# A change to a kernel

A Trainium2 kernel in raw Bass. Each change is traced through the code before it is run; then its result is given, and at the end why.

## The inputs

From the reference program:

~~~python
kernel_name = 'mk_conv_preact_d2_conv_nchw128_b36e5a'
~~~

The reference program's inputs, by name, type and shape:

~~~text
x: float32 [2, 128, 256, 256]
L0_conv_W_qkv: float32 [384, 128]
L0_conv_W_out: float32 [128, 128]
L0_conv_rel_height: float32 [23, 32]
L0_conv_rel_width: float32 [23, 32]
L1_conv_weight: float32 [128, 128, 3, 3]
L1_conv_bias: float32 [128]
~~~

## The kernel

This version passes the check below. Parts that the changes do not touch are left out, as marked.

~~~python
from contextlib import ExitStack
import concourse.bass as bass
from concourse import mybir
F32 = mybir.dt.float32
F16 = mybir.dt.float16
U32 = mybir.dt.uint32
ALU = mybir.AluOpType
ACT = mybir.ActivationFunctionType
AX = mybir.AxisListType
RMAX = bass.bass_isa.ReduceOp.max
B, C, H, W = 2, 128, 256, 256
HEADS, DH = 4, 32
WS, PAD = 8, 2
GROUP = C // 32
EPS = 1e-5
TILE, THRESHOLD = 32, 1e-6
PAR = 4
QS, KS = WS // 2, (WS + 2 * PAD) // 2
QN, KN = QS * QS, KS * KS
RN = QS + KS - 1
KR = KN + 2 * RN
ROWS = B * H
STRIPS = ROWS // WS
UNITS = 2 * STRIPS
UW = W // 2
NW = UW // WS
GW = 4
GROUPS = NW // GW
LC = UW + PAD
ZR = WS + 2 * PAD
PJ = (UW + 2 * PAD) // 2
PLANE = PJ * KS
QP = QS * UW // 2
KV = KS * (GW * QS + 2)
WK = KS * QS
PAIRS = 2 * GW
DSLOT = KV + WK
QB = C // 2
QBW = QB + 2 * QB * PAR * NW
CROWS = 8
CSTRIPS = ROWS // CROWS
CW = W + 2
TC = W // TILE
def view(t, p0, p1, off, dims):
    base = t[p0:p1, 0:1]
    return bass.AP(base.tensor, base.offset + off, [list(base.ap[0])] + [list(d) for d in dims])
def settled(eng, value):
    return value if isinstance(value, int) else eng.snap(value)
def need(eng, sem, value):
    if isinstance(value, int) and value <= 0:
        return
    eng.wait_ge(sem, value)
def conv_preact_program(nc, x_in, wqkv_in, wout_in, rel_in, wconv_in, bias_in, ident_in, gsum_in,
                        heads_in, shift_in, edge_in, x1_dram, out):
    with ExitStack() as ctx:
        def sb(name, cols, dt, stack=ctx):
            return stack.enter_context(nc.sbuf_tensor(f"sb_{name}", [128, cols], dt))
        wq_h, wq_l = sb("wq_h", 3 * C, F16), sb("wq_l", 3 * C, F16)
        wo_h, wo_l = sb("wo_h", C, F16), sb("wo_l", C, F16)
# ... lines 60 to 73 left out
        stats = sb("stats", UNITS * 2 * 6, F32)
# ... lines 75 to 79 left out
        tmax = sb("tmax", UNITS * 4, F32)
        tmin = sb("tmin", UNITS * 4, F32)
        def groupnorm_moments(phase):
            agg_done, sum_done, step_done, sqrt_done = (
                ctx.enter_context(nc.semaphore(f"{phase}_{n}")) for n in ("agg_done", "sum_done", "step_done", "sqrt_done"))
            with nc.psum_tensor(f"{phase}_ps", [128, 512], F32) as ps, nc.Block() as block:
                @block.vector
                def _(dve):
                    k = 0
                    def link(ins):
                        nonlocal k
                        k += 1
                        ins.then_inc(step_done, 1)
                        dve.wait_ge(step_done, k)
# ... lines 94 to 98 left out
                    link(dve.tensor_tensor(gn[0][:], mean, mean, ALU.mult))
                    dve.tensor_tensor(var, var, gn[0][:], ALU.add).then_inc(agg_done, 1)
                    dve.wait_ge(sum_done, 1)
                    link(dve.tensor_scalar(moments[:], ps[:, 0:2 * B], 1.0 / GROUP, None, ALU.mult))
                    gmean = view(moments, 0, 128, 0, [[2, B]])
# ... lines 104 to 125 left out
                def _(pe):
                    pe.wait_ge(agg_done, 1)
                    pe.matmul(ps[:, 0:2 * B], gsum[:], aggr[:], start=True, stop=True).then_inc(sum_done, 1)
                @block.scalar
                def _(act):
                    act.wait_ge(step_done, 8)
                    act.activation(gn[5][:], gn[3][:], ACT.Sqrt).then_inc(sqrt_done, 1)
        A_ROWS, A_RING = 16, 4
        A_TILES = ROWS // A_ROWS
        with ExitStack() as pa:
# ... lines 136 to 138 left out
            w_loaded = ctx.enter_context(nc.semaphore("w_loaded"))
            x_loaded = [ctx.enter_context(nc.semaphore(f"a_x_loaded{r}")) for r in range(A_RING)]
            x_used = ctx.enter_context(nc.semaphore("a_x_used"))
            max_done = ctx.enter_context(nc.semaphore("w_max_done"))
            all_done = ctx.enter_context(nc.semaphore("w_all_done"))
            w_step = ctx.enter_context(nc.semaphore("w_step"))
            w_hi = ctx.enter_context(nc.semaphore("w_hi"))
            w_norm = ctx.enter_context(nc.semaphore("w_norm"))
            SPANS = [(0, 3 * C + 2 * RN), (3 * C + 2 * RN, 4 * C + 2 * RN), (4 * C + 2 * RN, 13 * C + 2 * RN)]
            PARTS = [(0, 3 * C, wq_h, wq_l), (3 * C, 3 * C + 2 * RN, rel_h, rel_l),
                     (SPANS[1][0], SPANS[1][1], wo_h, wo_l), (SPANS[2][0], SPANS[2][1], wc_h, wc_l)]
            with nc.Block() as block:
                @block.sync
                def _(sp):
                    sp.dma_start(raw[:, 0:3 * C], wqkv_in).then_inc(w_loaded, 16)
                    sp.dma_start(raw[:, 3 * C:3 * C + 2 * RN], rel_in).then_inc(w_loaded, 16)
                    sp.dma_start(raw[:, SPANS[1][0]:SPANS[1][1]], wout_in).then_inc(w_loaded, 16)
                    sp.dma_start(raw[:, SPANS[2][0]:SPANS[2][1]], wconv_in).then_inc(w_loaded, 16)
# ... lines 157 to 162 left out
                    def load(row, r):
                        sp.dma_start(abuf[:, r * A_ROWS * W:(r + 1) * A_ROWS * W],
                                     x_in[:, bass.ds(row, A_ROWS), :]
                                     .rearrange("p a b -> p (a b)")).then_inc(x_loaded[r], 16)
# ... lines 167 to 174 left out
                def _(dve):
# ... lines 176 to 189 left out
                    dve.wait_ge(all_done, 1)
                    dve.tensor_scalar(amax_all[:], amax_all[:], 1e-30, None, ALU.max).then_inc(w_step, 1)
                    dve.wait_ge(w_step, 1)
                    dve.tensor_scalar(wscale[:].bitcast(U32), amax_all[:].bitcast(U32), 0x7F800000, None,
                                      ALU.bitwise_and).then_inc(w_step, 1)
                    dve.wait_ge(w_step, 2)
                    dve.reciprocal(winv[:], wscale[:]).then_inc(w_step, 1)
                    dve.tensor_scalar(alpha[:], wscale[:, 0:1], wscale[:, 0:1], DH ** -0.5, ALU.mult,
                                      ALU.mult).then_inc(w_step, 1)
# ... lines 199 to 210 left out
                def _(pool):
                    pool.wait_ge(max_done, 1)
                    pool.partition_all_reduce(amax_all[:], amax[:], 128, RMAX).then_inc(all_done, 1)
            groupnorm_moments("gn0")
        with ExitStack() as pb:
# ... lines 216 to 221 left out
            sem = {n: pb.enter_context(nc.semaphore(f"b_{n}")) for n in names}
            x_loaded, xr_loaded = ([pb.enter_context(nc.semaphore(f"b_{n}{h}")) for h in range(2)]
                                   for n in ("x_loaded", "xr_loaded"))
            xb = sb("xb", 2 * ZR * LC, F32, pb)
            zf = sb("zf", ZR * LC, F32, pb)
            zh, zl = sb("zh", 4 * PAR * PLANE, F16, pb), sb("zl", 4 * PAR * PLANE, F16, pb)
            qh, ql = sb("qh", PAR * QP, F16, pb), sb("ql", PAR * QP, F16, pb)
            KU = PAR * NW * KR
            kh, kl = sb("kh", 2 * KU, F16, pb), sb("kl", 2 * KU, F16, pb)
            qbh, qbl = sb("qbh", 2 * QBW, F16, pb), sb("qbl", 2 * QBW, F16, pb)
            NS = PAIRS * KN
            rel = sb("rel", 2 * PAIRS * 2 * RN, F32, pb)
            prod = sb("prod", 2 * PAIRS * KS * QS, F32, pb)
            brel = sb("brel", 2 * PAIRS * KS, F32, pb)
# ... lines 236 to 238 left out
            ssum = sb("ssum", 2 * PAIRS, F32, pb)
            srcp = sb("srcp", 2 * PAIRS, F32, pb)
            DB = PAIRS * DSLOT
# ... lines 242 to 245 left out
            oh, ol = sb("oh", 2 * 1024, F16, pb), sb("ol", 2 * 1024, F16, pb)
            x1 = sb("x1", 2 * WS * UW, F32, pb)
            def ps(name, cols=512, dt=F32):
                return pb.enter_context(nc.psum_tensor(name, [128, cols], dt))
            ps_q, ps_k, ps_v = ps("ps_q"), ps("ps_k"), ps("ps_v")
# ... lines 251 to 253 left out
            FIRST, LOOP = 6, 4
            TURNS = (UNITS - 3 - FIRST) // LOOP
            GT = UNITS * GROUPS
            def units(eng, body):
                for u in range(-3, FIRST):
                    body(u, u // 2, u % 4, lambda v, top: 0 <= v < top)
                with eng.Fori(0, TURNS) as i:
                    for c in range(LOOP):
                        body(i * LOOP + (FIRST + c), i * (LOOP // 2) + (FIRST + c) // 2, (FIRST + c) % 4,
                             lambda v, top: True)
                for u in range(FIRST + LOOP * TURNS, UNITS + 4):
                    body(u, u // 2, u % 4, lambda v, top: 0 <= v < top)
            def z_plane(t, slot, p, off, dims, p1=128):
                return view(t, 0, p1, (slot % 4) * PAR * PLANE + p * PLANE + off, dims)
            block = pb.enter_context(nc.Block())
            @block.sync
            def _(sp):
                def body(u, s, slot, on):
                    h = slot % 2
                    if on(u + 3, UNITS):
                        row = settled(sp, (s + (h + 3) // 2) * WS)
                        need(sp, sem["zf_done"], u + 2)
                        r = (slot + 3) % 2
                        sp.dma_start(view(xb, 0, 128, r * ZR * LC, [[LC, ZR], [1, LC]]),
                                     x_in[:, bass.ds(row, ZR),
                                          (UW - PAD) * r:(UW - PAD) * r + LC]).then_inc(x_loaded[r], 16)
                    if on(u - 3, UNITS):
                        row = settled(sp, (s - 1 - (1 - h)) * WS + 1)
                        sp.wait_ge(sem["x1_done"], (u - 2) * PAR)
                        sp.dma_start(x1_dram[:, bass.ds(row, WS), UW * (1 - h):UW * (1 - h) + UW],
                                     view(x1, 0, 128, (1 - h) * WS * UW, [[UW, WS], [1, UW]])
                                     ).then_inc(sem["x1_stored"], 16)
                    if on(u - 1, UNITS):
                        row = settled(sp, (s + (h - 1) // 2) * WS + PAD)
                        done = settled(sp, (u - 2) * 16)
                        need(sp, sem["x1_read"], done)
                        need(sp, sem["x1_stored"], done)
                        r = (slot + 3) % 2
                        sp.dma_start(view(x1, 0, 128, r * WS * UW, [[UW, WS], [1, UW]]),
                                     x_in[:, bass.ds(row, WS),
                                          UW * r:UW * r + UW]).then_inc(xr_loaded[r], 16)
                units(sp, body)
                sp.wait_ge(sem["x1_stored"], UNITS * 16)
            @block.tensor
            def _(pe):
                def project(p, slot, u, side):
                    piece = u * PAR + p
                    if p == 0:
                        pe.wait_ge(sem["zl_done"], u + 1)
                    need(pe, sem["ql_done"], piece)
                    if p in Y_BEFORE:
                        need(pe, sem["x1_done"], Y_BEFORE[p] + (u - 3) * PAR)
                    dq = [[KS, UW // 2], [1, QS]]
                    q_at = lambda z: z_plane(z, slot, p, KS + 1, dq)
                    pe.matmul(ps_q[:, 0:QP], wq_h[:, 0:C], q_at(zh), start=True, stop=False)
                    pe.matmul(ps_q[:, 0:QP], wq_h[:, 0:C], q_at(zl), start=False, stop=False)
                    pe.matmul(ps_q[:, 0:QP], wq_l[:, 0:C], q_at(zh), start=False, stop=True).then_inc(sem["q_mm"], 1)
                    need(pe, sem["kl_done"], piece)
                    k_at = lambda z: z_plane(z, slot, p, 0, [[1, PLANE]])
                    pe.matmul(ps_k[:, 0:PLANE], wq_h[:, C:2 * C], k_at(zh), start=True, stop=False)
                    pe.matmul(ps_k[:, 0:PLANE], wq_h[:, C:2 * C], k_at(zl), start=False, stop=False)
                    pe.matmul(ps_k[:, 0:PLANE], wq_l[:, C:2 * C], k_at(zh), start=False,
                              stop=True).then_inc(sem["k_mm"], 1)
                def transposes(m, par, py):
                    if py == 0:
                        pe.wait_ge(sem["pl_done"], m + 1)
# ... lines 320 to 329 left out
                def body(u, s, slot, on):
                    for g in range(GROUPS):
                        n = u * GROUPS + g
                        if on(n, GT):
                            if g == 0:
                                pe.wait_ge(sem["qbh_done"], u + 1)
                                pe.wait_ge(sem["qbl_done"], u + 1)
                                pe.wait_ge(sem["kl_done"], (u + 1) * PAR)
                            need(pe, sem["s2_done"], n - 1)
                            ub = slot % 2
                            for pr in range(PAIRS):
                                py, wj = divmod(pr, GW)
                                s_at = ps_s[g % 2][:, pr * KR:(pr + 1) * KR]
                                for px in range(2):
# ... lines 344 to 347 left out
                                    for t, (q, k) in enumerate(terms):
                                        last = pe.matmul(s_at, q[:, qc:qc + 2 * QB], k[:, kc:kc + KR],
                                                         start=(px == 0 and t == 0), stop=(px == 1 and t == 2))
                            last.then_inc(sem["s_mm"], 1)
                        if on(n - 3, GT):
                            transposes(n - 3, (g - 3) % 2, 0)
                        if g < 2 and on(u + 1, UNITS):
                            project(2 * g, slot + 1, u + 1, (slot + 1) % 2)
                        if on(n - 3, GT):
# ... lines 357 to 359 left out
                            for p in range(PAR):
# ... lines 361 to 364 left out
                                last = pe.matmul(v_out, z_at(zl), wq_h[:, 2 * C:3 * C], start=False, stop=True)
                            last.then_inc(sem["v_mm"], 1)
                        if on(n - 4, GT):
                            m, par = n - 4, g % 2
# ... lines 369 to 371 left out
                            for p in range(PAR):
# ... lines 373 to 375 left out
                                p_at = lambda part: view(pt, 0, KV, par * 2048 + py * 1024 + part * 128 + px * 64,
                                                         [[256, GW], [1, QB]])
                                pe.matmul(o_at, v_at(vh), p_at(0), start=True, stop=False)
                                pe.matmul(o_at, v_at(vh), p_at(1), start=False, stop=False)
                                last = pe.matmul(o_at, v_at(vl), p_at(0), start=False, stop=True)
                            last.then_inc(sem["o_mm"], 1)
                        if on(n - 3, GT):
                            transposes(n - 3, (g - 3) % 2, 1)
                        if g < 2 and on(u + 1, UNITS):
                            project(2 * g + 1, slot + 1, u + 1, (slot + 1) % 2)
                        if on(u - 2, UNITS):
                            piece = (u - 2) * PAR + g
                            if g == 0:
                                pe.wait_ge(sem["ol_done"], (u - 1) * GROUPS)
                            if g < 2:
                                need(pe, sem["ql_done"], QL_BEFORE(u, g))
                            need(pe, sem["x1_done"], piece)
                            ob = slot % 2
                            o_rhs = lambda o: o[:, ob * 1024 + g * QP:ob * 1024 + (g + 1) * QP]
                            pe.matmul(ps_q[:, 0:QP], wo_h[:], o_rhs(oh), start=True, stop=False)
                            pe.matmul(ps_q[:, 0:QP], wo_h[:], o_rhs(ol), start=False, stop=False)
                            pe.matmul(ps_q[:, 0:QP], wo_l[:], o_rhs(oh), start=False, stop=True
                                      ).then_inc(sem["y_mm"], 1)
                Y_BEFORE = {0: 0, 2: 1}
                def QL_BEFORE(u, g):
                    if not isinstance(u, int):
                        return (u + 1) * PAR + 2 * g + 2
                    return min((u + 1) * PAR + 2 * g + 2, UNITS * PAR)
                pe.wait_ge(sem["zeroed"], 3)
                units(pe, body)
            @block.vector
            def _(dve):
                for t in (zh, zl):
                    for slot in range(4):
                        last = dve.memset(view(t, 0, 128, slot * PAR * PLANE + (slot % 2) * (PJ - 1) * KS,
                                               [[PLANE, PAR], [1, KS]]), 0.0)
                for t in (dh, dl):
                    last = dve.memset(t[:], 0.0)
# ... lines 414 to 417 left out
                last.then_inc(sem["zeroed"], 1)
                def low_parts(u, h, p):
                    piece = (u + 1) * PAR + p
                    if p == 0:
                        need(dve, sem["qbl_done"], u + 1)
                    dve.wait_ge(sem["qh_done"], piece + 1)
                    dve.tensor_tensor(ql[:, p * QP:(p + 1) * QP], ps_q[:, 0:QP],
                                      qh[:, p * QP:(p + 1) * QP], ALU.subtract).then_inc(sem["ql_done"], 1)
                    dve.wait_ge(sem["kh_done"], piece + 1)
                    k_off = (1 - h) * KU + p * NW * KR
                    k_dims = [[KR, NW], [1, KN]]
                    dve.tensor_tensor(view(kl, 0, 128, k_off, k_dims),
                                      view(ps_k, 0, 128, 0, [[WK, NW], [1, KN]]),
                                      view(kh, 0, 128, k_off, k_dims), ALU.subtract).then_inc(sem["kl_done"], 1)
                def body(u, s, slot, on):
                    h = slot % 2
                    for g in range(GROUPS):
                        n = u * GROUPS + g
                        b0 = g % 2
                        b1 = 1 - b0
                        nn = slice(b0 * NS, (b0 + 1) * NS)
                        n8 = slice(b0 * PAIRS, (b0 + 1) * PAIRS)
                        spread = lambda t: view(t, 0, 128, b0 * PAIRS, [[1, PAIRS], [0, KN]])
                        by_pair = lambda t, b: view(t, 0, 128, b * NS, [[KN, PAIRS], [1, KN]])
                        if on(n - 1, GT):
                            dve.wait_ge(sem["prod_done"], n)
                            dve.tensor_reduce(brel[:], view(prod, 0, 128, 0, [[QS, 2 * PAIRS * KS], [1, QS]]),
                                              AX.X, ALU.add).then_inc(sem["b_done"], 1)
                        if on(n - 2, GT):
                            dve.wait_ge(sem["exp_done"], n - 1)
                            dve.tensor_reduce(ssum[:, n8], by_pair(sp_, b0), AX.X, ALU.add
                                              ).then_inc(sem["sum_done"], 1)
                        if g == 3 and on(u - 3, UNITS):
                            for c in range(2):
                                last = dve.bn_stats(stats[:, bass.ds((u - 3) * 12 + c * 6, 6)],
                                                    x1[:, (1 - h) * WS * UW + c * 512:(1 - h) * WS * UW + (c + 1) * 512])
                            last.then_inc(sem["x1_read"], 16)
                        if on(n, GT):
                            dve.wait_ge(sem["s_mm"], n + 1)
                            need(dve, sem["prod_done"], n - 1)
                            dve.tensor_copy(view(rel, 0, 128, b0 * PAIRS * 2 * RN, [[2 * RN, PAIRS], [1, 2 * RN]]),
                                            view(ps_s[g % 2], 0, 128, KN, [[KR, PAIRS], [1, 2 * RN]])
                                            ).then_inc(sem["rel_out"], 1)
                        if on(n - 2, GT):
                            dve.wait_ge(sem["sum_done"], n - 1)
                            dve.reciprocal(srcp[:, n8], ssum[:, n8]).then_inc(sem["rcp_done"], 1)
                        if on(u - 2 if g else u - 3, UNITS):
                            xu, xp, xh = (u - 2, g - 1, h) if g else (u - 3, PAR - 1, 1 - h)
                            if xp == 0:
                                dve.wait_ge(xr_loaded[h], s * 16)
                            dve.wait_ge(sem["y_mm"], xu * PAR + xp + 1)
                            off = xh * WS * UW + (xp // 2) * UW + xp % 2
                            dims = [[2 * UW, QS], [2, UW // 2]]
                            dve.scalar_tensor_tensor(view(x1, 0, 128, off, dims),
                                                     view(ps_q, 0, 128, 0, [[1, QS], [QS, UW // 2]]),
                                                     oscale[:, 0:1], view(x1, 0, 128, off, dims), ALU.mult, ALU.add
                                                     ).then_inc(sem["x1_done"], 1)
                        if on(n - 2, GT):
                            dve.wait_ge(sem["rcp_done"], n - 1)
                            dve.tensor_tensor(by_pair(sp_, b0), by_pair(sp_, b0), spread(srcp), ALU.mult
                                              ).then_inc(sem["norm_done"], 1)
                        if on(n - 1, GT):
                            dve.wait_ge(sem["e_done"], n)
                            need(dve, sem["pl_done"], n - 2)
                            dve.tensor_tensor(by_pair(sp_, b1), view(ps_s[1 - g % 2], 0, 128, 0, [[KR, PAIRS], [1, KN]]),
                                              view(erel, 0, 128, 0, [[KN, PAIRS], [1, KN]]), ALU.add
                                              ).then_inc(sem["s2_done"], 1)
                        if g < 2 and on(u + 1, UNITS):
                            low_parts(u, h, 2 * g)
                        if on(n - 1, GT):
                            dve.wait_ge(sem["s2_done"], n)
                            need(dve, sem["sub_done"], n - 2)
                            dve.tensor_reduce(smax[:, b1 * PAIRS:(b1 + 1) * PAIRS], by_pair(sp_, b1), AX.X, ALU.max
                                              ).then_inc(sem["max_done"], 1)
                        if on(n - 2, GT):
                            dve.wait_ge(sem["ph_done"], n - 1)
                            d_dims = [[DSLOT, PAIRS], [1, KN]]
                            dve.tensor_tensor(view(dl, 0, 128, b0 * DB, d_dims),
                                              view(sp_, 0, 128, b0 * NS, [[KN, PAIRS], [1, KN]]),
                                              view(dh, 0, 128, b0 * DB, d_dims), ALU.subtract
                                              ).then_inc(sem["pl_done"], 1)
                        if g < 2 and on(u + 1, UNITS):
                            low_parts(u, h, 2 * g + 1)
                        if on(n - 3, GT):
                            dve.wait_ge(sem["vh_done"], n - 2)
                            dve.tensor_tensor(vl[0:KV, b1 * 512:(b1 + 1) * 512], ps_v[0:KV, :],
                                              vh[0:KV, b1 * 512:(b1 + 1) * 512], ALU.subtract
                                              ).then_inc(sem["vl_done"], 1)
                        if on(n - 3, GT):
                            dve.wait_ge(sem["t_mm"], 2 * (n - 2))
                            dve.tensor_copy(pt[0:KV, b1 * 2048 + 1024:b1 * 2048 + 2048], ps_t[0:KV, :]
                                            ).then_inc(sem["pt1_done"], 1)
                        if g == 2 and on(u + 2, UNITS):
                            dve.wait_ge(x_loaded[h], (s + 2) * 16)
                            need(dve, sem["zl_done"], u + 2)
                            s2_ = s + 1
                            for part, (r0, r1) in enumerate(((0, PAD), (PAD, ZR - PAD), (ZR - PAD, ZR))):
                                last = dve.tensor_scalar(zf[:, r0 * LC:r1 * LC],
                                                         xb[:, (h * ZR + r0) * LC:(h * ZR + r1) * LC],
                                                         mean_t[:, bass.ds(s2_, 1)],
                                                         rstd_t[:, bass.ds(s2_ + part * STRIPS, 1)],
                                                         ALU.subtract, ALU.mult)
                            last.then_inc(sem["zf_done"], 1)
                        if g in (0, 2) and on(u - 3, UNITS):
                            if g == 0:
                                dve.wait_ge(sem["x1_done"], (u - 2) * PAR)
                            t, op = (tmax, ALU.max) if g == 0 else (tmin, ALU.min)
                            dve.tensor_reduce(t[:, bass.ds((u - 3) * 4, 4)],
                                              view(x1, 0, 128, (1 - h) * WS * UW, [[TILE, 4], [UW, WS], [1, TILE]]),
                                              AX.XY, op)
                dve.wait_ge(sem["zeroed"], 3)
                units(dve, body)
            @block.scalar
            def _(act):
                def high_parts(u, h, p):
                    piece = (u + 1) * PAR + p
                    if p == 0:
                        need(act, sem["qbh_done"], u + 1)
                    act.wait_ge(sem["q_mm"], piece + 1)
                    act.copy(qh[:, p * QP:(p + 1) * QP], ps_q[:, 0:QP]).then_inc(sem["qh_done"], 1)
                    if p == 0:
                        need(act, sem["s_mm"], u * GROUPS)
                    act.wait_ge(sem["k_mm"], piece + 1)
                    act.copy(view(kh, 0, 128, (1 - h) * KU + p * NW * KR, [[KR, NW], [1, KN]]),
                             view(ps_k, 0, 128, 0, [[WK, NW], [1, KN]])).then_inc(sem["kh_done"], 1)
                def body(u, s, slot, on):
                    h = slot % 2
                    for g in range(GROUPS):
                        n = u * GROUPS + g
                        b0, b1 = g % 2, 1 - g % 2
                        if on(n - 2, GT):
                            act.wait_ge(sem["sub_done"], n - 1)
                            act.activation(sp_[:, b0 * NS:(b0 + 1) * NS], sp_[:, b0 * NS:(b0 + 1) * NS], ACT.Exp,
                                           scale=alpha[:, 0:1]).then_inc(sem["exp_done"], 1)
                        if on(n - 3, GT):
                            act.wait_ge(sem["t_mm"], 2 * (n - 3) + 1)
                            need(act, sem["o_mm"], n - 4)
                            act.copy(pt[0:KV, b1 * 2048:b1 * 2048 + 1024], ps_t[0:KV, :]
                                     ).then_inc(sem["pt0_done"], 1)
                        if on(n - 2, GT):
                            act.wait_ge(sem["norm_done"], n - 1)
                            need(act, sem["t_mm"], 2 * (n - 3))
                            act.copy(view(dh, 0, 128, b0 * DB, [[DSLOT, PAIRS], [1, KN]]),
                                     view(sp_, 0, 128, b0 * NS, [[KN, PAIRS], [1, KN]])
                                     ).then_inc(sem["ph_done"], 1)
                        if g < 2 and on(u + 1, UNITS):
                            high_parts(u, h, 2 * g)
                        if on(n - 3, GT):
                            act.wait_ge(sem["v_mm"], n - 2)
                            need(act, sem["o_mm"], n - 4)
                            act.copy(vh[0:KV, b1 * 512:(b1 + 1) * 512], ps_v[0:KV, :]).then_inc(sem["vh_done"], 1)
                        if on(n - 4, GT):
                            act.wait_ge(sem["o_mm"], n - 3)
                            need(act, sem["ol_done"], n - 5)
                            for hd in range(HEADS):
                                last = act.copy(view(of, DH * hd, DH * hd + DH, b0 * 256, [[QN, PAR * GW], [1, QN]]),
                                                view(ps_o, DH * hd, DH * hd + DH, hd * QN, [[QB, PAR * GW], [1, QN]]))
                            last.then_inc(sem["ext_done"], 1)
                        if g < 2 and on(u + 1, UNITS):
                            high_parts(u, h, 2 * g + 1)
                        if on(n - 4, GT):
                            act.wait_ge(sem["ext_done"], n - 3)
                            need(act, sem["y_mm"], (u - 2) * PAR)
                            act.copy(view(oh, 0, 128, ((slot - 1) % 2) * 1024 + g * GW * QN,
                                          [[QP, PAR], [1, GW * QN]]),
                                     view(of, 0, 128, b0 * 256, [[GW * QN, PAR], [1, GW * QN]])
                                     ).then_inc(sem["oh_done"], 1)
                        if g == 2 and on(u + 2, UNITS):
                            act.wait_ge(sem["zf_done"], u + 3)
                            need(act, sem["v_mm"], (u - 1) * GROUPS)
                            for py in range(2):
                                off = ((slot + 2) % 4) * PAR * PLANE + 2 * py * PLANE + (1 - h) * KS
                                last = act.copy(view(zh, 0, 128, off, [[PLANE, 2], [KS, LC // 2], [1, KS]]),
                                                view(zf, 0, 128, py * LC, [[1, 2], [2, LC // 2], [2 * LC, KS]]))
                            last.then_inc(sem["zh_done"], 1)
                        if g >= 2 and on(u + 1, UNITS):
                            if g == 2:
                                need(act, sem["s_mm"], u * GROUPS)
                                act.wait_ge(sem["qh_done"], (u + 2) * PAR)
                            for hd in (2 * g - 4, 2 * g - 3):
                                last = act.copy(view(qbh, DH * hd, DH * hd + DH, (1 - h) * QBW + QB + hd * QN,
                                                     [[2 * QB, PAR * NW], [1, QN]]),
                                                view(qh, DH * hd, DH * hd + DH, 0, [[QN, PAR * NW], [1, QN]]))
                            if g == 3:
                                last.then_inc(sem["qbh_done"], 1)
                act.wait_ge(sem["zeroed"], 3)
                units(act, body)
            @block.gpsimd
            def _(pool):
                for t in (qbh, qbl):
                    pool.memset(t[:], 0.0).then_inc(sem["zeroed"], 1)
                pool.wait_ge(sem["zeroed"], 3)
                def layout(u, h, p):
                    if p == 0:
                        need(pool, sem["s_mm"], u * GROUPS)
                    pool.wait_ge(sem["ql_done"], (u + 1) * PAR + p + 1)
                    last = pool.tensor_tensor(
                        view(qbl, 0, 128, (1 - h) * QBW + p * NW * 2 * QB + QB, [[2 * QB, NW], [QN, HEADS], [1, QN]]),
                        view(ql, 0, 128, p * QP, [[QN, NW], [0, HEADS], [1, QN]]),
                        view(heads, 0, 128, 0, [[0, NW], [1, HEADS], [0, QN]]), ALU.mult)
                    if p == PAR - 1:
                        last.then_inc(sem["qbl_done"], 1)
                def body(u, s, slot, on):
                    h = slot % 2
                    for g in range(GROUPS):
                        n = u * GROUPS + g
                        b0, b1 = g % 2, 1 - g % 2
                        if on(n - 1, GT):
                            pool.wait_ge(sem["b_done"], n)
                            need(pool, sem["s2_done"], n - 1)
                            pool.tensor_tensor(view(erel, 0, 128, 0, [[KN, PAIRS], [KS, KS], [1, KS]]),
                                               view(brel, 0, 128, 0, [[KS, PAIRS], [0, KS], [1, KS]]),
                                               view(brel, 0, 128, PAIRS * KS, [[KS, PAIRS], [1, KS], [0, KS]]),
                                               ALU.add).then_inc(sem["e_done"], 1)
                        if on(n, GT):
                            pool.wait_ge(sem["rel_out"], n + 1)
                            need(pool, sem["b_done"], n)
                            for ax in range(2):
                                last = pool.tensor_tensor(
                                    view(prod, 0, 128, ax * PAIRS * KS * QS, [[KS * QS, PAIRS], [QS, KS], [1, QS]]),
                                    view(rel, 0, 128, b0 * PAIRS * 2 * RN + ax * RN, [[2 * RN, PAIRS], [1, KS], [1, QS]]),
                                    view(shift, 0, 128, ax * QS, [[0, PAIRS], [0, KS], [1, QS]]), ALU.mult)
                            last.then_inc(sem["prod_done"], 1)
                        if g in (1, 2) and on(u + 1, UNITS):
                            layout(u, h, 2 * g - 2)
# ... lines 643 to 659 left out
                        if g == 3 and on(u + 2, UNITS):
                            pool.wait_ge(sem["zh_done"], u + 3)
                            for py in range(2):
                                dims = [[PLANE, 2], [KS, LC // 2], [1, KS]]
# ... lines 664 to 671 left out
        TR = ROWS // TILE
        SPT = TILE // CROWS
        with ExitStack() as pf:
            ext = [sb(f"tile_ext{j}", TR * TC, F32, pf) for j in range(2)]
            tabs = sb("tile_abs", TR * TC, F32, pf)
            f_step = ctx.enter_context(nc.semaphore("f_step"))
            f_all = ctx.enter_context(nc.semaphore("f_all"))
# ... lines 679 to 682 left out
                    def link(ins):
                        nonlocal k
                        k += 1
                        ins.then_inc(f_step, 1)
                        dve.wait_ge(f_step, k)
# ... lines 688 to 714 left out
                def _(pool):
                    pool.wait_ge(f_step, 9)
                    pool.partition_all_reduce(tabs[:], ext[0][:], 128, RMAX).then_inc(f_all, 1)
        with ExitStack() as pc:
            names = ("zf_done", "zh_done", "zl_done", "conv_mm", "ev_done", "out_done", "pads", "edges")
            sem = {n: pc.enter_context(nc.semaphore(f"c_{n}")) for n in names}
            CZ = CROWS + 2
            BLK = CROWS * W // 512
            XR = 4
            x_loaded = [pc.enter_context(nc.semaphore(f"c_x_loaded{r}")) for r in range(XR)]
            stored = [pc.enter_context(nc.semaphore(f"c_stored{r}")) for r in range(2)]
# ... lines 726 to 731 left out
            ps_c = pc.enter_context(nc.psum_tensor("ps_c", [128, 2 * BLK * 512], F32))
            CFIRST, CTURNS = 5, 14
            def strips(eng, body):
                for j in range(-3, CFIRST):
                    body(j, j // XR, j % XR, lambda v: 0 <= v < CSTRIPS)
                with eng.Fori(0, CTURNS) as i:
                    for c in range(XR):
                        body(i * XR + (CFIRST + c), i + (CFIRST + c) // XR, (CFIRST + c) % XR, lambda v: True)
                for j in range(CFIRST + XR * CTURNS, CSTRIPS + 1):
                    body(j, j // XR, j % XR, lambda v: 0 <= v < CSTRIPS)
# ... lines 742 to 788 left out
            def _(act):
                def body(j, t, slot, on):
                    if on(j + 1):
                        act.wait_ge(sem["zf_done"], j + 2)
                        need(act, sem["conv_mm"], j * BLK)
                        o = ((slot + 1) % 2) * CZ * CW
                        act.copy(view(ch, 0, 128, o + 1, [[CW, CZ], [1, W]]),
                                 view(cf, 0, 128, 0, [[W, CZ], [1, W]])).then_inc(sem["zh_done"], 1)
                    if on(j):
                        for q in range(BLK):
# ... lines 799 to 806 left out
            def _(dve):
# ... lines 808 to 811 left out
                def body(j, t, slot, on):
                    if on(j + 1):
# ... lines 814 to 816 left out
                        for part, (r0, rn) in enumerate(((0, 1), (1, CROWS), (CZ - 1, 1))):
                            for tc in range(TC):
                                dims, off = [[W, rn], [1, TILE]], r0 * W + tc * TILE
                                last = dve.tensor_scalar(view(cf, 0, 128, off, dims), view(xc, 0, 128, r + off, dims),
                                                         mean_t[:, bass.ds(j + 1, 1)],
                                                         ctab[:, bass.ds((j + 1) * TC + part * CSTRIPS * TC + tc, 1)],
                                                         ALU.subtract, ALU.mult)
                        last.then_inc(sem["zf_done"], 1)
                    if on(j):
                        for q in range(BLK):
# ... lines 827 to 833 left out
                            if q == 0 and on(j + 1):
                                dve.wait_ge(sem["zh_done"], j + 2)
                                zo = ((slot + 1) % 2) * CZ * CW + 1
                                dve.tensor_tensor(view(cl, 0, 128, zo, [[CW, CZ], [1, W]]),
# ... lines 838 to 840 left out
                    elif on(j + 1):
                        dve.wait_ge(sem["zh_done"], j + 2)
                        zo = ((slot + 1) % 2) * CZ * CW + 1
                        dve.tensor_tensor(view(cl, 0, 128, zo, [[CW, CZ], [1, W]]),
# ... lines 845 to 848 left out
def kernel(x, L0_conv_W_qkv, L0_conv_W_out, L0_conv_rel_height, L0_conv_rel_width, L1_conv_weight, L1_conv_bias):
# ... lines 850 to 857 left out
    rel = np.concatenate([np.asarray(t)[lo:hi:2].T for t in (L0_conv_rel_height, L0_conv_rel_width)], axis=1)
    rel = np.tile(rel, (HEADS, 1))
# ... lines 860 to 863 left out
    first = np.tile((np.arange(STRIPS) % (STRIPS // B) != 0), (128, 1))
    final = np.tile((np.arange(STRIPS) % (STRIPS // B) != STRIPS // B - 1), (128, 1))
# ... lines 866 to 878 left out
    aps = [nc.dram_tensor(n, a.shape, mybir.dt.from_np(a.dtype), kind="ExternalInput").ap() for n, a in arrays.items()]
    x1 = nc.dram_tensor("x1", (C, ROWS + 2, W), F32, kind="Internal").ap()
    out = nc.dram_tensor("out", (C, ROWS, W), F32, kind="ExternalOutput").ap()
# ... lines 882 to 885 left out
~~~

## The check

Each version is built for the chip and then run in the instruction-level simulator with its race detector on. The run must end, and the outputs must be finite and agree with the reference within bounds. A version can fail by a data race, a semaphore race, a deadlock, NaN or inf, wrong values, a read of memory that it has not written, or a refusal by the build. The simulator fills memory that was never written with NaN and refuses most reads of bytes that still belong to an earlier tile.

## Change 1, to the kernel above

~~~diff
--- before.py
+++ after.py
@@ -301,8 +301,6 @@
                     if p == 0:
                         pe.wait_ge(sem["zl_done"], u + 1)
                     need(pe, sem["ql_done"], piece)
-                    if p in Y_BEFORE:
-                        need(pe, sem["x1_done"], Y_BEFORE[p] + (u - 3) * PAR)
                     dq = [[KS, UW // 2], [1, QS]]
                     q_at = lambda z: z_plane(z, slot, p, KS + 1, dq)
                     pe.matmul(ps_q[:, 0:QP], wq_h[:, 0:C], q_at(zh), start=True, stop=False)
@@ -387,20 +385,13 @@
                             piece = (u - 2) * PAR + g
                             if g == 0:
                                 pe.wait_ge(sem["ol_done"], (u - 1) * GROUPS)
-                            if g < 2:
-                                need(pe, sem["ql_done"], QL_BEFORE(u, g))
                             need(pe, sem["x1_done"], piece)
                             ob = slot % 2
                             o_rhs = lambda o: o[:, ob * 1024 + g * QP:ob * 1024 + (g + 1) * QP]
-                            pe.matmul(ps_q[:, 0:QP], wo_h[:], o_rhs(oh), start=True, stop=False)
-                            pe.matmul(ps_q[:, 0:QP], wo_h[:], o_rhs(ol), start=False, stop=False)
-                            pe.matmul(ps_q[:, 0:QP], wo_l[:], o_rhs(oh), start=False, stop=True
+                            pe.matmul(ps_q[:, QP:2 * QP], wo_h[:], o_rhs(oh), start=True, stop=False)
+                            pe.matmul(ps_q[:, QP:2 * QP], wo_h[:], o_rhs(ol), start=False, stop=False)
+                            pe.matmul(ps_q[:, QP:2 * QP], wo_l[:], o_rhs(oh), start=False, stop=True
                                       ).then_inc(sem["y_mm"], 1)
-                Y_BEFORE = {0: 0, 2: 1}
-                def QL_BEFORE(u, g):
-                    if not isinstance(u, int):
-                        return (u + 1) * PAR + 2 * g + 2
-                    return min((u + 1) * PAR + 2 * g + 2, UNITS * PAR)
                 pe.wait_ge(sem["zeroed"], 3)
                 units(pe, body)
             @block.vector
@@ -447,11 +438,6 @@
                             dve.wait_ge(sem["exp_done"], n - 1)
                             dve.tensor_reduce(ssum[:, n8], by_pair(sp_, b0), AX.X, ALU.add
                                               ).then_inc(sem["sum_done"], 1)
-                        if g == 3 and on(u - 3, UNITS):
-                            for c in range(2):
-                                last = dve.bn_stats(stats[:, bass.ds((u - 3) * 12 + c * 6, 6)],
-                                                    x1[:, (1 - h) * WS * UW + c * 512:(1 - h) * WS * UW + (c + 1) * 512])
-                            last.then_inc(sem["x1_read"], 16)
                         if on(n, GT):
                             dve.wait_ge(sem["s_mm"], n + 1)
                             need(dve, sem["prod_done"], n - 1)
@@ -469,7 +455,7 @@
                             off = xh * WS * UW + (xp // 2) * UW + xp % 2
                             dims = [[2 * UW, QS], [2, UW // 2]]
                             dve.scalar_tensor_tensor(view(x1, 0, 128, off, dims),
-                                                     view(ps_q, 0, 128, 0, [[1, QS], [QS, UW // 2]]),
+                                                     view(ps_q, 0, 128, QP, [[1, QS], [QS, UW // 2]]),
                                                      oscale[:, 0:1], view(x1, 0, 128, off, dims), ALU.mult, ALU.add
                                                      ).then_inc(sem["x1_done"], 1)
                         if on(n - 2, GT):
@@ -482,13 +468,25 @@
                             dve.tensor_tensor(by_pair(sp_, b1), view(ps_s[1 - g % 2], 0, 128, 0, [[KR, PAIRS], [1, KN]]),
                                               view(erel, 0, 128, 0, [[KN, PAIRS], [1, KN]]), ALU.add
                                               ).then_inc(sem["s2_done"], 1)
-                        if g < 2 and on(u + 1, UNITS):
-                            low_parts(u, h, 2 * g)
                         if on(n - 1, GT):
                             dve.wait_ge(sem["s2_done"], n)
                             need(dve, sem["sub_done"], n - 2)
                             dve.tensor_reduce(smax[:, b1 * PAIRS:(b1 + 1) * PAIRS], by_pair(sp_, b1), AX.X, ALU.max
                                               ).then_inc(sem["max_done"], 1)
+                        if g == 2 and on(u - 3, UNITS):
+                            dve.wait_ge(sem["x1_done"], (u - 2) * PAR)
+                            for c in range(2):
+                                dve.bn_stats(stats[:, bass.ds((u - 3) * 12 + c * 6, 6)],
+                                             x1[:, (1 - h) * WS * UW + c * 512:(1 - h) * WS * UW + (c + 1) * 512])
+                        if g >= 2 and on(u - 3, UNITS):
+                            t, op = (tmax, ALU.max) if g == 2 else (tmin, ALU.min)
+                            last = dve.tensor_reduce(t[:, bass.ds((u - 3) * 4, 4)],
+                                              view(x1, 0, 128, (1 - h) * WS * UW, [[TILE, 4], [UW, WS], [1, TILE]]),
+                                              AX.XY, op)
+                            if g == 3:
+                                last.then_inc(sem["x1_read"], 16)
+                        if g < 2 and on(u + 1, UNITS):
+                            low_parts(u, h, 2 * g)
                         if on(n - 2, GT):
                             dve.wait_ge(sem["ph_done"], n - 1)
                             d_dims = [[DSLOT, PAIRS], [1, KN]]
@@ -496,18 +494,18 @@
                                               view(sp_, 0, 128, b0 * NS, [[KN, PAIRS], [1, KN]]),
                                               view(dh, 0, 128, b0 * DB, d_dims), ALU.subtract
                                               ).then_inc(sem["pl_done"], 1)
-                        if g < 2 and on(u + 1, UNITS):
-                            low_parts(u, h, 2 * g + 1)
                         if on(n - 3, GT):
                             dve.wait_ge(sem["vh_done"], n - 2)
                             dve.tensor_tensor(vl[0:KV, b1 * 512:(b1 + 1) * 512], ps_v[0:KV, :],
                                               vh[0:KV, b1 * 512:(b1 + 1) * 512], ALU.subtract
                                               ).then_inc(sem["vl_done"], 1)
+                        if g < 2 and on(u + 1, UNITS):
+                            low_parts(u, h, 2 * g + 1)
                         if on(n - 3, GT):
                             dve.wait_ge(sem["t_mm"], 2 * (n - 2))
                             dve.tensor_copy(pt[0:KV, b1 * 2048 + 1024:b1 * 2048 + 2048], ps_t[0:KV, :]
                                             ).then_inc(sem["pt1_done"], 1)
-                        if g == 2 and on(u + 2, UNITS):
+                        if g == 1 and on(u + 2, UNITS):
                             dve.wait_ge(x_loaded[h], (s + 2) * 16)
                             need(dve, sem["zl_done"], u + 2)
                             s2_ = s + 1
@@ -518,13 +516,6 @@
                                                          rstd_t[:, bass.ds(s2_ + part * STRIPS, 1)],
                                                          ALU.subtract, ALU.mult)
                             last.then_inc(sem["zf_done"], 1)
-                        if g in (0, 2) and on(u - 3, UNITS):
-                            if g == 0:
-                                dve.wait_ge(sem["x1_done"], (u - 2) * PAR)
-                            t, op = (tmax, ALU.max) if g == 0 else (tmin, ALU.min)
-                            dve.tensor_reduce(t[:, bass.ds((u - 3) * 4, 4)],
-                                              view(x1, 0, 128, (1 - h) * WS * UW, [[TILE, 4], [UW, WS], [1, TILE]]),
-                                              AX.XY, op)
                 dve.wait_ge(sem["zeroed"], 3)
                 units(dve, body)
             @block.scalar
@@ -554,6 +545,26 @@
                             need(act, sem["o_mm"], n - 4)
                             act.copy(pt[0:KV, b1 * 2048:b1 * 2048 + 1024], ps_t[0:KV, :]
                                      ).then_inc(sem["pt0_done"], 1)
+                        if g == 2 and on(u + 2, UNITS):
+                            act.wait_ge(sem["zf_done"], u + 3)
+                            need(act, sem["v_mm"], (u - 1) * GROUPS)
+                            for py in range(2):
+                                off = ((slot + 2) % 4) * PAR * PLANE + 2 * py * PLANE + (1 - h) * KS
+                                last = act.copy(view(zh, 0, 128, off, [[PLANE, 2], [KS, LC // 2], [1, KS]]),
+                                                view(zf, 0, 128, py * LC, [[1, 2], [2, LC // 2], [2 * LC, KS]]))
+                            last.then_inc(sem["zh_done"], 1)
+                        if g in (1, 3) and on(u + 1, UNITS):
+                            p = 0 if g == 1 else 2
+                            if g == 1:
+                                need(act, sem["s_mm"], u * GROUPS)
+                            act.wait_ge(sem["qh_done"], (u + 1) * PAR + p + 2)
+                            for hd in range(HEADS):
+                                last = act.copy(view(qbh, DH * hd, DH * hd + DH,
+                                                     (1 - h) * QBW + p * NW * 2 * QB + QB + hd * QN,
+                                                     [[2 * QB, 2 * NW], [1, QN]]),
+                                                view(qh, DH * hd, DH * hd + DH, p * QP, [[QN, 2 * NW], [1, QN]]))
+                            if g == 3:
+                                last.then_inc(sem["qbh_done"], 1)
                         if on(n - 2, GT):
                             act.wait_ge(sem["norm_done"], n - 1)
                             need(act, sem["t_mm"], 2 * (n - 3))
@@ -582,24 +593,6 @@
                                           [[QP, PAR], [1, GW * QN]]),
                                      view(of, 0, 128, b0 * 256, [[GW * QN, PAR], [1, GW * QN]])
                                      ).then_inc(sem["oh_done"], 1)
-                        if g == 2 and on(u + 2, UNITS):
-                            act.wait_ge(sem["zf_done"], u + 3)
-                            need(act, sem["v_mm"], (u - 1) * GROUPS)
-                            for py in range(2):
-                                off = ((slot + 2) % 4) * PAR * PLANE + 2 * py * PLANE + (1 - h) * KS
-                                last = act.copy(view(zh, 0, 128, off, [[PLANE, 2], [KS, LC // 2], [1, KS]]),
-                                                view(zf, 0, 128, py * LC, [[1, 2], [2, LC // 2], [2 * LC, KS]]))
-                            last.then_inc(sem["zh_done"], 1)
-                        if g >= 2 and on(u + 1, UNITS):
-                            if g == 2:
-                                need(act, sem["s_mm"], u * GROUPS)
-                                act.wait_ge(sem["qh_done"], (u + 2) * PAR)
-                            for hd in (2 * g - 4, 2 * g - 3):
-                                last = act.copy(view(qbh, DH * hd, DH * hd + DH, (1 - h) * QBW + QB + hd * QN,
-                                                     [[2 * QB, PAR * NW], [1, QN]]),
-                                                view(qh, DH * hd, DH * hd + DH, 0, [[QN, PAR * NW], [1, QN]]))
-                            if g == 3:
-                                last.then_inc(sem["qbh_done"], 1)
                 act.wait_ge(sem["zeroed"], 3)
                 units(act, body)
             @block.gpsimd
~~~

### Trace

1. The hunks, in the diff's order.
   - PE `project`: the `x1_done` wait before the q matmuls for p = 0 and 2 is removed.
   - PE y projection: the `ql_done` wait (`QL_BEFORE`) is removed; the output moves from `ps_q[:, 0:QP]` to `ps_q[:, QP:2 * QP]`; both helpers are deleted.
   - DVE: `bn_stats` moves from g = 3 to g = 2, behind a wait on `x1_done`.
   - DVE: the x1 update reads `ps_q` from offset QP.
   - DVE: tmax/tmin move from g = 0, 2 to g = 2, 3; the increment of `x1_read` moves to tmin.
   - DVE: `low_parts(2g)` goes behind the smax reduce, and `low_parts(2g+1)` behind the vl subtract.
   - DVE: the zf block moves from g = 2 to g = 1.
   - ACT: the zh copy moves earlier within g = 2; the qbh copy moves from g = 2, 3 (two heads each) to g = 1, 3 (two pieces each).

2. Geometry of `ps_q`. `QP = QS * UW // 2` = 4 * 128 // 2 = 256. `ps("ps_q")` has 512 fp32 columns, 2048 bytes per partition, which is one bank. Thus q lies in columns 0-255 and y in columns 256-511. Both are in bounds, byte-disjoint, and in one bank on all four quadrants. The legality of the new operand is clean: 256 columns, fp32, inside one bank.

3. Does the shared bank spoil the accumulation? The first y matmul has `start=True`, and the Trainium skill's PSUM page says that such a matmul clears the bits of the whole bank, not the data. The three q matmuls are consecutive on PE, and so are the three y matmuls. Neither group is open when the other starts, so no partial sum is overwritten.

4. Are the bytes reused safely? y is guarded by `need(pe, sem["x1_done"], piece)`: at u = 6, g = 1, piece = 17, so 17 earlier updates have drained columns 256-511. q is guarded by `need(pe, sem["ql_done"], piece)`. By address, the two removed waits are no longer needed.

5. What else did those waits order? They kept PE's writes of one kind away from the other engines' reads of the other kind. Take u = 6, g = 0, when `project(0)` and `project(1)` of unit 7 have run. `project(1)` has piece 29 and increments `q_mm` to 30. ACT then runs `act.copy(qh[...], ps_q[:, 0:QP])`, and DVE later runs the ql subtract, which reads `ps_q[:, 0:QP]` and raises `ql_done` to 30.
   After `project(1)`, PE reaches y of unit 4, piece 16. Its waits are `ol_done` >= 20 and `x1_done` >= 16. Before the change it also waited for `ql_done` >= (6+1)*4 + 0 + 2 = 30, exactly that subtract.

6. Does another wait imply `ql_done` >= 30? `x1_done` >= 16 comes from the DVE update for unit 3, p = 3, at g = 0, before `low_parts` in that body. `ol_done` >= 20 concerns unit 4's o groups; the last, m = 19, is n - 4 at n = 23, in body 5. The k matmuls of `project(1)` wait for `kl_done` >= 29, which is piece 28's. None refers to the ql subtract of piece 29. PE can therefore write columns 256-511 while ACT or DVE reads columns 0-255 of the same bank.

7. The opposite direction, with `Y_BEFORE` gone. At u = 6, g = 1, `project(2)` of unit 7 (piece 30) needs only `ql_done` >= 30 before its q matmuls. Earlier it also needed `x1_done` >= 1 + 12 = 13. With `project` called as u + 1 = 7, that is 1 + (7 - 3) * 4 = 17, so 13 is corrected to 17: the DVE update of y piece 16. That update comes at g = 1 on DVE, after `y_mm` >= 17. `ql_done` >= 30 is raised by `low_parts` at g = 0, earlier in DVE's queue. So PE's writes to columns 0-255 are unordered with DVE's read of columns 256-511.

8. Does disjoint addressing excuse this? The skill's PSUM page states that a TensorE write and a VectorE or ScalarE access to one bank and quadrant at the same time collide even at disjoint columns, that hardware does not arbitrate, and that the guard must be by bank and quadrant. All 128 partitions are used on both sides, so no quadrant separates them.
   How likely is overlap? After `q_mm`, PE has three k matmuls of PLANE = 66 * 6 = 396 columns, then y. ACT must copy q, and DVE must finish pl and vl before `low_parts(1)` now that it sits after vl. The later subtract lies well within reach of y. The loop repeats this for 128 units.

9. Could the DVE reorder hang? At g, `low_parts(2g)` needs `high_parts(2g)`, which on ACT follows ph, which needs `norm_done`, issued earlier by DVE. vl needs `vh_done`, from `v_mm`, which PE issues after `project(2g)` and before `project(2g+1)`. `project(2g+1)` needs `ql_done` of `low_parts(2g)`, before vl. Then `low_parts(2g+1)` follows. No printed edge turns back; the waits at lines 357-359 and 369-371 and part of `transposes` are left out.

10. zf at g = 1. It needs `zl_done` >= u + 2, produced by Pool at g = 3 of body u - 1 (partly left out). ACT's zh at g = 2 waits `zf_done` >= u + 3, from DVE's g = 1; nothing visible that DVE needs by then lies behind ACT's g = 2. This closes.

11. qbh. At g = 1 ACT waits `qh_done` >= (u+1)*4 + 2, raised by its own g = 0; at g = 3 the value is (u+1)*4 + 4, raised by g = 1. Offsets: p = 2 gives source 512 and destination 2*16*128 = 4096 further on, with 32 windows. Together p = 0 and 2 cover the original 64. `s_mm` >= u*4 frees the slot. This closes.

12. x1 readers. tmin at g = 3 now raises `x1_read`, behind `bn_stats` and tmax on VectorE's FIFO. The load for the next unit of that parity waits for (u-2)*16, and the DVE consumes it in the next body. `x1_done` >= (u-2)*4 precedes the first read at g = 2. This closes.

13. Weighing. The data flow, slots and counters hold, and the bytes in `ps_q` are separate. The one fault is steps 5 to 8: for the pairs traced there, the removed waits were the only order between PE writes and ACT/DVE reads in one PSUM bank, and the two halves still share that bank. The forecast is a PSUM bank conflict, reported as a race. The remaining doubt is whether the detector judges by bank or by bytes; judged by bytes alone, the version would pass.

Verdict before the run: it fails with a data race (chance of passing: 36 in 100).

### Result

The version failed with a data race.

~~~text
PsumBankConflict: PSUM bank conflict (core 0): Activation READ(ps_q) and the earlier PE WRITE(ps_q) both use PSUM bank 0, partitions 0-31, and nothing orders them: the earlier instruction is PE instruction #748 and engine Activation is only synchronized with PE instructions through #742.
Prior Instruction I-1561 :  PE Matmult out=[dt.float32@ps_q_set+256:[[512, 128], [1, 256]]] in=[dt.float16@sb_oh_set:[[2048, 128], [1, 256]], dt.float16@sb_wo_l_set:[[128, 128], [1, 128]]] start_tensor_calc=False stop_tensor_calc=True tile_size=(128, 128) tile_position=(0, 0)  update:S[b_y_mm]++1
Current Instruction I-10366 : ACT TensorCopy wait:S[b_q_mm]>=14 out=[dt.float16@sb_qh_set+256:[[1024, 128], [1, 256]]] in=[dt.float32@ps_q_set:[[512, 128], [1, 256]]]  update:S[b_qh_done]++1
~~~

## Trying a fix

Steps 5 to 8 found it: PE #748 is y piece 0 at `ps_q+256`; Activation's copy of q piece 13 (`q_mm` >= 14) is synchronized only through #742. A spare bank is unlikely, so bank-level waits must return, also for the reverse direction in `project` (step 7).

~~~diff
--- before.py
+++ after.py
@@ -302,4 +302,6 @@
                         pe.wait_ge(sem["zl_done"], u + 1)
                     need(pe, sem["ql_done"], piece)
+                    if p in (0, 2):
+                        need(pe, sem["x1_done"], (u - 3) * PAR + p // 2)
                     dq = [[KS, UW // 2], [1, QS]]
                     q_at = lambda z: z_plane(z, slot, p, KS + 1, dq)
@@ -386,4 +388,6 @@
                             if g == 0:
                                 pe.wait_ge(sem["ol_done"], (u - 1) * GROUPS)
+                            if g < 2 and on(u + 1, UNITS):
+                                need(pe, sem["ql_done"], (u + 1) * PAR + 2 * g + 2)
                             need(pe, sem["x1_done"], piece)
                             ob = slot % 2
~~~

At u = 2, g = 0 the y write now waits for `ql_done` >= 14, whose subtract follows Activation's copy; `project` waits for the y reads before it writes q. The new risk is a cycle with the moved `low_parts(2g+1)`: it needs `vh_done` and `project(2g+1)`, both from PE work ahead of y, so none is printed. The run stopped early, so a fault in the other moved blocks or the left-out lines may still show. Chance of passing: 85 in 100.

The patched version passed the check.

The run confirms the order that both waits restore, without the feared cycle; neither wait was tested alone, and the patched version was not run on a chip. The patch cures the fault and keeps the VectorE and ScalarE moves and y's columns 256-511. It gives up the overlap of q with y that the split sought. "A spare bank is unlikely" guesses at left-out lines.

## Why change 1 failed

The rule is in the message and in the Trainium skill's PSUM page: engines must be kept apart by bank and quadrant, disjoint columns included.

Before the change, `need(pe, sem["ql_done"], QL_BEFORE(u, g))` protected the reads of q. At u = 2, g = 0 it asked for min(3*4+0+2, 512) = 14. `Y_BEFORE` protected the reads of y.

On a chip an overlap raises `PSUM_COLLISION` with wrong data (not run), so a run on a chip can be harmed too.

The trace in hindsight. Steps 5 and 6 decided it; the reported pair is the same pattern at u = 2 instead of u = 6.

Step 8 is false in "The loop repeats this for 128 units": both `on(u - 2, UNITS)` and `on(u + 1, UNITS)` must hold, so u runs from 2 to 126, which is 125 bodies. Its estimate of overlap in time was a guess.

The result settles the doubt of step 13: the checker judges by bank. Step 7's second direction was not reported; the patched version restores the `x1_done` wait and does not have it. Step 9 rested partly on left-out waits, and the failing run stopped too early to settle it; the patched version keeps the `low_parts` order of step 9 and the moves of steps 10 to 12, and it ran to its end.

To carry over. When a change gives two PSUM results disjoint columns and drops the waits between them, check whether both still lie in one bank and quadrant; if so, each engine's access to one result still needs an order against the other engines' accesses to the other, reads against reads included.
